# A change to a kernel

A Trainium2 kernel in raw Bass. Each change is traced through the code before it is run; then its result is given, and at the end why.

## The inputs

From the reference program:

~~~python
kernel_name = 'mk_adj_resnorm_d4_adj_64_3a7f29'
~~~

The reference program's inputs, by name, type and shape:

~~~text
x: float32 [3327, 64]
adj: float32 [3327, 3327]
L0_gnn_W: float32 [2, 128, 64]
L1_gnn_t: float32 [1]
L2_gnn_weight: float32 [64, 64]
L2_gnn_bias: float32 [64]
L3_gnn_W: float32 [64, 64]
L3_gnn_Theta: float32 [64, 64]
L3_gnn_Wq: float32 [64, 64]
L3_gnn_bq: float32 [64]
L3_gnn_Wv: float32 [64, 64]
L3_gnn_bv: float32 [64]
~~~

## The kernel

This version passes the check below. Parts that the changes do not touch are left out, as marked.

~~~python
from contextlib import ExitStack
import concourse.bass as bass
import numpy as np
from concourse import mybir
F32 = mybir.dt.float32
BF16 = mybir.dt.bfloat16
I16 = mybir.dt.int16
I8 = mybir.dt.int8
ALU = mybir.AluOpType
ACT = mybir.ActivationFunctionType
X = mybir.AxisListType.X
RMAX = bass.bass_isa.ReduceOp.max
RADD = bass.bass_isa.ReduceOp.add
N = 3327
D = 64
P = 128
NB = (N + P - 1) // P
NP = NB * P
HALF = NP // 2
HB = NB // 2
RING = 4
EARLY_RING = 8
BANK = 512
# ... lines 24 to 31 stand in the diff
HUGE = 1e30
NEIGHBOURS = 100
DECAY_SHIFT = 27
MARK = 1 << 14
THETA0, THETA_MAX, LAM = 0.000244, 0.0003, 0.1
EARLY_WEIGHTS = ["w0_agg", "w0_self", "w1_agg", "w1_self", "decay_w"]
# ... lines 38 to 41 left out
BASE = {}
_n = 0
for _name, _count in PASSES:
    BASE[_name] = _n
# ... lines 46 to 48 left out
DESCENDING = {"hop1"}
AGGS = ["hop0", "hop1", "ode", "decay", "edge0", "down0", "up0", "edge1", "down1", "up1"]
PRODUCTS = ["att0", "cos0", "att1", "cos1"]
# ... lines 52 to 63 left out
def steps_of(name):
    return 3 * RING if name.startswith("att") else RING
def piece_place(name, k, c):
    if name.startswith("att"):
        return (4 * k + c) % 3, 3
    return ((0, 2), (1, 2), (2, 5), (0, 3))[c] if k % 2 == 0 else ((1, 3), (2, 3), (0, 3), (1, 3))[c]
# ... lines 70 to 72 left out
def build_program(nc, adj, adj_t, x_nodes, x_feat, early_weights, late_weights, rows, bq, consts, decay_consts, x_kept, out):
    ctx = ExitStack()
    with ctx:
        def sb(name, cols, dt):
            return ctx.enter_context(nc.sbuf_tensor(name, [P, cols], dt))
        def sem(name):
            return ctx.enter_context(nc.semaphore(name))
# ... lines 80 to 83 left out
        pairs = sb("pairs", 2 * NP, F32)
        prod = [pairs[:, i * NP:(i + 1) * NP] for i in range(2)]
        agg_f = pairs[:, 0:HALF]
# ... lines 87 to 96 stand in the diff
            off[0] += words
            return a
# ... lines 99 to 128 stand in the diff
        decay_bias, value_bias, query_bias = rowt[:, 0:D], rowt[:, D:2 * D], rowt[:, 2 * D:2 * D + 1]
        cst = sb("cst", 2 * P + 2 * NB, F32)
        ident, twice = cst[:, 0:P], cst[:, P:2 * P]
        real, not_real = cst[:, 2 * P:2 * P + NB], cst[:, 2 * P + NB:2 * P + 2 * NB]
        ident_b = sb("ident_b", P, BF16)
        zeros_b = sb("zeros_b", P, BF16)
        ones_b = sb("ones_b", BANK, BF16)
# ... lines 136 to 138 left out
        small = {n: sb(n, NB, F32) for n in
                 ("mean", "var", "structural", "colsum", "imp", "comp", "blocked", "norm", "rnorm",
                  "conn", "node_z", "node_e", "dv", "edeg")}
        tiny = {n: sb(n, 1, F32) for n in ("pmax", "gmax", "ngmax", "psum_", "gsum", "thr", "query_shift")}
# ... lines 143 to 149 left out
        ps = ctx.enter_context(nc.psum_tensor("ps", [P, 8 * BANK], F32))
        def bank(b, cols=BANK, at=0):
            return ps[:, b * BANK + at:b * BANK + at + cols]
        def by_half(t):
# ... lines 154 to 171 stand in the diff
        early_loaded = [sem(f"early_loaded{i}") for i in range(EARLY_RING)]
        block_done = sem("block_done")
        stat_ready = sem("stat_ready")
        const_loaded = sem("const_loaded")
        consts_made = sem("consts_made")
        consts_cast = sem("consts_cast")
        evac_act = sem("evac_act")
        evac_dve = sem("evac_dve")
# ... lines 180 to 184 left out
        dve_chain = sem("dve_chain")
# ... lines 186 to 198 left out
        kept_read = sem("kept_read")
        proj_psum = sem("proj_psum")
        proj_read = sem("proj_read")
# ... lines 202 to 223 stand in the diff
        exp_done = sem("exp_done")
        rz_done = sem("rz_done")
        rz_ready = sem("rz_ready")
        row_cut = sem("row_cut")
        pruned = sem("pruned")
# ... lines 229 to 249 left out
        block = ctx.enter_context(nc.Block())
# ... lines 251 to 270 left out
        def slot_of(name, k):
            return place_of(name, k)[0]
        @block.sync
        def _(sp):
            sp.dma_start(xw[:, :], x_nodes).then_inc(const_loaded, 16)
            sp.dma_start(xt, x_feat).then_inc(const_loaded, 16)
            sp.dma_start(cst[:, :], consts).then_inc(const_loaded, 16)
            sp.dma_start(early_wt, early_weights).then_inc(const_loaded, 16)
# ... lines 279 to 285 stand in the diff
                def load(k, i):
                    n = BASE[name] + k
                    row = i * (-ring * P) + (NB - 1 - k) * P if down_rows else i * (ring * P) + k * P
                    row = row if isinstance(row, int) else sp.snap(row)
                    used = n + 1 + EARLY_RING - ring
                    sp.wait_ge(block_done, EARLY_RING + EARLY if name == "edge0" and k < 2 else i * ring + used)
                    slot, loaded, _ = place_of(name, k)
                    if quarter is None:
                        src, dst = source[bass.ds(row, P), :], slot[:, :]
                    else:
                        src = source[bass.ds(row, P), :].rearrange("p (h n) -> p h n", h=2)
                        src = src[:, :, quarter * QUART:(quarter + 1) * QUART]
                        dst = slot[:, 0:2 * QUART].rearrange("p (h n) -> p h n", h=2)
# ... lines 299 to 313 left out
            for it in range(2):
# ... lines 315 to 323 left out
                if it == 1:
                    sp.wait_ge(down_ready, 2)
                    sp.dma_start(xw[:, :], x_kept).then_inc(kept, 16)
                stream(f"up{it}", adj_t)
            sp.wait_ge(out_ready, 1)
            sp.dma_start(out, blocks3(cur[:, :])[:, :, :]).then_inc(stored, 16)
            sp.wait_ge(stored, 16)
        @block.gpsimd
        def _(pool):
            pool.memset(zeros_b[:, :], 0.0).then_inc(consts_made, 1)
            pool.memset(ones_b[:, :], 1.0).then_inc(consts_made, 1)
# ... lines 335 to 345 stand in the diff
                    pool.wait_ge(block_done, i * ring + (BASE[name] + k + EARLY_RING - 1))
                    at = i * (-ring * D) + (NB - 1 - k) * D if name in DESCENDING else i * (ring * D) + k * D
                    pool.tensor_copy(stat[:, k % 2 * D:(k % 2 + 1) * D], source[:, bass.ds(at, D)])\
                        .then_inc(stat_ready, 1)
                each_block(pool, copy, ring)
            def feed_decay(q):
                def copy(k, i):
                    pool.wait_ge(decay_used, i * EARLY_RING + (q * NB + k + 3))
                    at = i * (-EARLY_RING * 3 * D) + (NB - 1 - k) * 3 * D
                    pool.tensor_copy(stat3[k % 2], support3[:, bass.ds(at, 3 * D)]).then_inc(stat_ready, 1)
# ... lines 356 to 370 left out
            pool.wait_ge(support_ready, 1)
            feed_decay(0)
            feed_decay(1)
# ... lines 374 to 390 stand in the diff
                feed(f"down{it}", cur)
                pool.wait_ge(up_ready, it + 1)
                feed(f"up{it}", cur)
        @block.tensor
        def _(pe):
            pe.sem_inc(block_done, EARLY_RING)
            pe.sem_inc(piece_read, 5)
# ... lines 398 to 405 left out
            def mm(o, l, r, start=True, stop=True):
                return pe.matmul(o, l, r, start=start, stop=stop, skip_group_check=True)
            def aggregate(name, pruned_base=None, between=None):
                ring = ring_of(name)
                def step(k, i):
                    if pruned_base is None:
                        slot = landed(pe, name, k, i)
                    else:
                        slot = slot_of(name, k)
                        pe.wait_ge(pruned, i * ring + (pruned_base + k + 1))
                    pe.wait_ge(stat_ready, i * ring + (stats_before[name] + k + 1))
                    s = stat[:, k % 2 * D:(k % 2 + 1) * D]
                    for o, w in HALF_CHUNKS:
                        for h in range(2):
                            last = mm(ps[h * D:(h + 1) * D, o:o + w], s, slot[:, h * HALF + o:h * HALF + o + w],
                                      start=k == 0)
                    last.then_inc(block_done, 1)
# ... lines 423 to 429 stand in the diff
                with pe.Fori(0, (NB - first) // ring) as i:
                    for k in range(first, first + ring):
                        step(k, i)
            def fold(e, right, first=4, also=None):
                pe.wait_ge(evac_act, e + 1)
                pe.wait_ge(evac_dve, e + 1)
                return to_nodes(agg_f, right, first, also)
            def to_nodes(left, right, first, also=None):
                for b in range(HB):
                    o = ps[:, first * BANK + b * P:first * BANK + (b + 1) * P]
                    last = mm(o, left[:, b * P:(b + 1) * P], right, stop=also is None)
                    if also is not None:
                        last = mm(o, xt[:, b * P:(b + 1) * P], also, start=False)
                return last
            def to_features(source, first):
                for b in range(HB):
                    for h in range(2):
                        last = mm(ps[h * D:(h + 1) * D, first * BANK + b * P:first * BANK + (b + 1) * P],
                                  source[:, (h * HB + b) * D:(h * HB + b + 1) * D], ident)
                return last
            def on_both_partition_halves(left, right, h, first):
# ... lines 451 to 462 stand in the diff
            aggregate("hop0")
            fold(0, W["w0_agg"], also=W["w0_self"]).then_inc(folded, 1)
            features_round(1)
# ... lines 466 to 475 left out
            for q in range(2):
# ... lines 477 to 490 left out
                def step(k, i, last_block=False, q=q, marks=marks, own_bits=own_bits):
                    dw = decay[k % 2].bitcast(BF16)
                    for c, (o, w) in enumerate(QUART_CHUNKS):
# ... lines 494 to 502 left out
                        for part in range(3):
                            for s in range(2):
                                last = mm(ps[s * D:(s + 1) * D, (4 + 2 * q + c) * BANK:(4 + 2 * q + c) * BANK + w],
                                          stat3[k % 2][:, part * D:(part + 1) * D],
                                          dw[:, s * QUART + o:s * QUART + o + w], start=False)
                    last.then_inc(decay_used, 1)
# ... lines 509 to 514 left out
                with pe.Fori(0, NB // EARLY_RING) as i:
                    for k in range(EARLY_RING):
                        step(k, i)
# ... lines 518 to 549 stand in the diff
                        w = min(w, N - o)
# ... lines 551 to 592 stand in the diff
                                        ident)
                last.then_inc(colsum_t, 1)
            for it in range(2):
# ... lines 596 to 600 left out
                def between(k, it=it):
                    if k == 1:
                        on_both_partition_halves(W["query_w"], xt, 0, 4).then_inc(query_half, 1)
                    elif k == 5:
                        pe.wait_ge(query_f32, 2 * it + 1)
                        on_both_partition_halves(W["query_w"], xt, 1, 4).then_inc(query_half, 1)
# ... lines 607 to 645 stand in the diff
                pe.wait_ge(up_ready, it + 1)
                def turn(k, i, c, it=it):
                    o, w = HALF_CHUNKS[c]
                    if c == 0:
                        pe.wait_ge(col_ready, i * RING + (it * NB + k + 1))
                    pe.wait_ge(up_pruned, i * (4 * RING) + (4 * (it * NB + k) + c + 1))
                    for h in range(2):
                        for t in range(0, w, P):
                            last = mm(bank(4 + 2 * (c % 2) + h, P, t),
                                      sign_cols[k % 2][:, h * HALF + o + t:h * HALF + o + t + P], ident_b[:, :])
                    last.then_inc(signs_t, 1)
# ... lines 657 to 679 left out
        def _(act):
            def evac(n_done, e):
                act.wait_ge(block_done, EARLY_RING + n_done)
                act.activation(agg_f[:, 0:2 * BANK], ps[:, 0:2 * BANK], ACT.Copy).then_inc(evac_act, 1)
# ... lines 684 to 709 left out
            for q in range(2):
                def relu(k, i, q=q):
                    act.wait_ge(decay_used, i * EARLY_RING + (q * NB + k + 3))
                    for c, (o, w) in enumerate(QUART_CHUNKS):
                        act.wait_ge(tri_done, i * (4 * EARLY_RING) + (4 * (q * NB + k) + 2 * c + 1))
                        dst = decay[k % 2].bitcast(I16)[:, o:o + w]
                        act.activation(dst, bank(c, w), ACT.Relu).then_inc(relu_act, 1)
                each_block(act, relu, EARLY_RING)
# ... lines 718 to 745 stand in the diff
                                   accum_out=rowsum[:, k % 2:k % 2 + 1]).then_inc(exp_done, 1)
                each_block(act, lambda k, i: exps(k, i, 2 * it))
                def node_exp(r):
# ... lines 749 to 767 stand in the diff
                    act.wait_ge(row_cut, i * RING + (it * NB + k + 1))
# ... lines 769 to 775 stand in the diff
                root(small["dv"][:, :], small["node_z"][:, :], deg_sq, it + 1, deg_rt)
                evac(BASE[f"up{it}"], 5 + 3 * it)
                act.wait_ge(down_ready, it + 1)
                def columns(k, i):
                    act.wait_ge(signs_t, i * (4 * RING) + (4 * (it * NB + k) + 4))
                    at = i * (RING * P) + k * P
                    dst = sign_cols[k % 2].rearrange("p (b n) -> p b n", b=NB)
                    act.activation(dst, signs3[:, :, bass.ds(at, P)], ACT.Copy).then_inc(col_ready, 1)
# ... lines 784 to 788 left out
        def _(dve):
            links = [0]
            def link(ins):
                links[0] += 1
                ins.then_inc(dve_chain, 1)
                dve.wait_ge(dve_chain, links[0])
            def evac(n_done, cols=HALF - 2 * BANK):
                dve.wait_ge(block_done, EARLY_RING + n_done)
                dve.tensor_copy(agg_f[:, 2 * BANK:HALF], ps[:, 2 * BANK:HALF]).then_inc(evac_dve, 1)
# ... lines 798 to 801 left out
            def layernorm():
# ... lines 803 to 806 left out
                for h in range(2):
                    b = slice(h * HB, (h + 1) * HB)
                    dve.tensor_tensor(s[:, b], s[:, b], per_node(mean[:, :])[:, b], ALU.subtract).then_inc(centred, 1)
                for h in range(2):
                    b = slice(h * HB, (h + 1) * HB)
                    dve.wait_ge(squared, 2 * lns[0] + h + 1)
                    last = dve.tensor_reduce(mean[:, b], q[:, b], axis=X, op=ALU.add)
                link(last)
                dve.tensor_scalar(mean[:, :], mean[:, :], 1.0 / D, None, ALU.mult).then_inc(ln_var, 1)
                lns[0] += 1
                dve.wait_ge(ln_sd, lns[0])
                link(dve.reciprocal(small["var"][:, :], small["var"][:, :]))
# ... lines 819 to 826 stand in the diff
            dve.wait_ge(tanh_done, 1)
            link(dve.tensor_tensor(scr_a, scr_a, xw[:, :], ALU.add))
            layernorm().then_inc(x_ready, 1)
# ... lines 830 to 854 left out
            for q in range(2):
# ... lines 856 to 863 left out
                with dve.Fori(0, NB // EARLY_RING) as i:
                    for k in range(EARLY_RING):
                        dve.wait_ge(decay_used, i * EARLY_RING + (q * NB + k + 3))
# ... lines 867 to 872 left out
            dve.tensor_copy(agg_f[:, QUART:HALF], bank(6, QUART)).then_inc(evac_dve, 1)
            dve.wait_ge(folded, 4)
            dve.wait_ge(biased, 1)
            link(dve.tensor_tensor(by_half(scr_a), node_psum(0), by_half(scr_b), ALU.add))
# ... lines 877 to 892 stand in the diff
                    landed(dve, name, k, i * (steps // RING))
# ... lines 894 to 905 stand in the diff
                g, steps = PRODUCTS.index(name), steps_of(name)
                dve.wait_ge(piece_read, i * (4 * steps) + ((g * NB + k) * 4 + 4 + 5))
                one = slice(k % 2, k % 2 + 1)
                dve.tensor_reduce(negmax[:, one], max4[:, 4 * (k % 2):4 * (k % 2) + 4], axis=X, op=ALU.max, negate=True)\
                    .then_inc(negmax_ready, 1)
                if name.startswith("att"):
                    dve.memset(gates[:, 8 + k % 2:9 + k % 2], 0.0).then_inc(block_done, 1)
            def product_pass(name, scale, finish=None):
# ... lines 914 to 916 left out
                def block(k, i):
                    product_piece(name, k, i, 0)
                    if finish is not None:
                        scale(k - 1, i)
                    product_piece(name, k, i, 1)
                    if finish is None:
                        scale(k - 1, i)
                    product_piece(name, k, i, 2)
                    product_piece(name, k, i, 3)
                    product_max(name, k, i)
                    if finish is not None:
                        finish(k - 1, i)
# ... lines 929 to 939 left out
            def column_sums(g, dst):
                dve.wait_ge(colsum_t, g + 1)
                for h, rows_, cols, at in ((0, (0, 4), 3, 0), (1, (0, 2), 3, 12), (1, (2, 4), 4, 18)):
                    v = bank(6 + h).rearrange("p (s r z) -> p r s z", r=4, z=32)[:, rows_[0]:rows_[1], 0:cols, 0]
                    o = dst[:, at:at + (rows_[1] - rows_[0]) * cols].rearrange("p (r s) -> p r s", s=cols)
                    last = dve.tensor_copy(o, v)
                return last
            def node_softmax(r, threshold, dst):
                dve.tensor_reduce(tiny["pmax"][:, :], small["node_z"][:, :], axis=X, op=ALU.max).then_inc(part_max, 1)
                dve.wait_ge(all_max, r + 1)
                dve.tensor_scalar(tiny["ngmax"][:, :], tiny["gmax"][:, :], -1.0, None, ALU.mult).then_inc(soft_bias, 1)
                dve.wait_ge(all_sum, r + 1)
                link(dve.tensor_scalar(tiny["thr"][:, :], tiny["gsum"][:, :], threshold, None, ALU.mult))
                link(dve.tensor_scalar(dst, small["node_e"][:, :], tiny["thr"][:, :], None, ALU.is_ge))
            for it in range(2):
# ... lines 955 to 961 stand in the diff
                dve.tensor_copy(by_half(xw[:, :]), node_psum(4)).then_inc(proj_read, 1)
                dve.wait_ge(proj_read, it + 1)
                link(dve.tensor_tensor(scr_b, xw[:, :], xw[:, :], ALU.mult))
                link(dve.tensor_reduce(S["imp"], blocks3(scr_b), axis=X, op=ALU.add))
                dve.tensor_scalar(S["imp"], S["imp"], 1e-16, None, ALU.max).then_inc(struct_sq, 1)
# ... lines 967 to 980 stand in the diff
                    dve.wait_ge(rz_done, i * steps + (it * NB + k + 1))
# ... lines 982 to 993 stand in the diff
                link(dve.tensor_scalar(S["imp"], S["structural"], 0.5, None, ALU.mult))
                link(dve.scalar_tensor_tensor(out=S["imp"], in0=S["colsum"], scalar=0.5 / N, in1=S["imp"],
                                              op0=ALU.mult, op1=ALU.add))
                link(dve.tensor_tensor(S["imp"], S["imp"], real, ALU.mult))
# ... lines 998 to 1020 stand in the diff
                    at = bass.ds(i * RING + k, 1)
                    dve.scalar_tensor_tensor(out=cut[:, one], in0=rowsum[:, one], scalar=th_edge,
                                             in1=S["blocked"][:, at], op0=ALU.mult, op1=ALU.add).then_inc(row_cut, 1)
                def prune(k, i):
                    one = slice(k % 2, k % 2 + 1)
                    at = bass.ds(i * RING + k, 1)
                    slot = slot_of(f"cos{it}", k)
                    dve.wait_ge(row_cut, i * RING + (it * NB + k + 1))
                    dve.scalar_tensor_tensor(out=slot[:, 0:N], in0=prod[k % 2][:, 0:N], scalar=cut[:, one],
                                             in1=slot[:, 0:N], op0=ALU.is_ge, op1=ALU.mult,
                                             accum_out=S["conn"][:, at]).then_inc(pruned, 1)
# ... lines 1032 to 1086 left out
def kernel(x, adj, L0_gnn_W, L1_gnn_t, L2_gnn_weight, L2_gnn_bias, L3_gnn_W, L3_gnn_Theta, L3_gnn_Wq, L3_gnn_bq,
# ... lines 1088 to 1092 left out
    def nodes(a):
        return np.ascontiguousarray(a.reshape(NB, P, -1).transpose(1, 0, 2).reshape(P, -1))
    x, adj = f(x), f(adj)
    xp = np.zeros((NP, D), np.float32)
# ... lines 1097 to 1102 stand in the diff
        t = np.zeros((P, P), np.float32)
        t[:D, :D] = t[D:, D:] = m
        return t
    early = np.concatenate([twice_diagonal(m) for m in
                            (w0[0, :D], w0[0, D:], w0[1, :D], w0[1, D:], f(L2_gnn_weight))], 1)
    late = np.concatenate([twice_diagonal(m) for m in (f(L3_gnn_W), f(L3_gnn_Theta), f(L3_gnn_Wv))]
                          + [np.tile(f(L3_gnn_Wq), (2, 2))], 1)
# ... lines 1110 to 1112 left out
    twice = np.tile(np.eye(D, dtype=np.float32), (2, 2))
    real = np.ones((P, NB), np.float32)
    real[N - (NB - 1) * P:, NB - 1] = 0
    consts = np.concatenate([eye, twice, real, np.where(real > 0, 0, -HUGE).astype(np.float32)], 1)
# ... lines 1117 to 1123 stand in the diff
    args = [nc.dram_tensor(n, a.shape, F32, kind="ExternalInput").ap() for n, a in arrays.items()]
    kept = nc.dram_tensor("x_kept", (P, NB * D), F32, kind="Internal").ap()
    out = nc.dram_tensor("out", (P, NB, D), F32, kind="ExternalOutput").ap()
# ... lines 1127 to 1130 left out
~~~

## The check

Each version is built for the chip and then run in the instruction-level simulator with its race detector on. The run must end, and the outputs must be finite and agree with the reference within bounds. A version can fail by a data race, a semaphore race, a deadlock, NaN or inf, wrong values, a read of memory that it has not written, or a refusal by the build. The simulator fills memory that was never written with NaN and refuses most reads of bytes that still belong to an earlier tile.

## Change 1, to the kernel above

~~~diff
--- before.py
+++ after.py
@@ -24,8 +24,7 @@
 HALF_CHUNKS = [(o, min(BANK, HALF - o)) for o in range(0, HALF, BANK)]
 QUART = HALF // 2
 QUART_CHUNKS = [(o, min(BANK, QUART - o)) for o in range(0, QUART, BANK)]
-PIECE = NP // 4
-PIECES = [(o, min(PIECE, NP - o)) for o in range(0, NP, PIECE)]
+PIECE = HALF // 4
 ROW_CHUNKS = [(3 * P * c, 3 * P) for c in range(6)] + [(18 * P, 4 * P), (22 * P, 4 * P)]
 LO, HI = slice(0, D), slice(D, P)
 LN_EPS = 1e-5
@@ -87,10 +86,9 @@
         col_rows = pairs[:, HALF:HALF + 2 * BANK]
         xw = sb("xw", NB * D, F32)
         cur = sb("cur", NB * D, F32)
-        right12 = sb("right12", NP, BF16)
-        right21 = sb("right21", NP, BF16)
-        right31 = sb("right31", NP, BF16)
-        cos13 = cur[:, :].bitcast(BF16)
+        hats = sb("hats", NP + HALF, F32)
+        hat_left, hat_right = hats[:, 0:NP], hats[:, NP:NP + HALF]
+        early_b, late_b, decay_b = (hats[:, i * HALF:(i + 1) * HALF].bitcast(BF16) for i in range(3))
         off = [0]
         def work(words):
             a = arena[:, off[0]:off[0] + words]
@@ -99,30 +97,22 @@
         xt = work(HALF)
         scr_a = work(NB * D)
         scr_b = work(NB * D)
-        full = work(NP)
-        rest = work(NP)
-        part1 = work(NP // 2).bitcast(BF16)
-        part2 = work(NP // 2).bitcast(BF16)
-        part3 = work(NP // 2).bitcast(BF16)
-        query12 = work(NP // 2).bitcast(BF16)
-        query13 = work(NP // 2).bitcast(BF16)
+        query = work(NP)
+        edge_right = work(HALF)
+        diagonals = work(HALF).bitcast(BF16)
         assert off[0] <= NB * NP // 4
         early_slots = slots + [arena[:, NB * NP // 4 - i * NP:NB * NP // 4 - (i - 1) * NP]
                                for i in range(1, EARLY_RING - RING + 1)]
-        hat12, hat21 = (full[:, i * NP // 2:(i + 1) * NP // 2].bitcast(BF16) for i in range(2))
-        hat31, hat13 = (rest[:, i * NP // 2:(i + 1) * NP // 2].bitcast(BF16) for i in range(2))
-        diagonals = part1
-        mask_row = part2
-        support3 = full.bitcast(BF16)[:, 0:NB * 3 * D]
+        support3 = query.bitcast(BF16)[:, 0:NB * 3 * D]
         nbr = [pairs[:, HALF + i * QUART:HALF + (i + 1) * QUART].bitcast(BF16) for i in range(4)]
         decay = [pairs[:, HALF + (4 + i) * QUART:HALF + (5 + i) * QUART] for i in range(2)]
-        tri = right31[:, 0:P]
-        rest_tri = right31[:, P:2 * P]
-        start_bits = right31[:, 2 * P:3 * P]
-        stat3 = [right31[:, (3 + 2 * i) * P:(3 + 2 * i) * P + 3 * D] for i in range(2)]
-        sign_cols = [right12[:, :], right21[:, :]]
+        tri = decay_b[:, 0:P]
+        rest_tri = decay_b[:, P:2 * P]
+        start_bits = decay_b[:, 2 * P:3 * P]
+        stat3 = [decay_b[:, (3 + 2 * i) * P:(3 + 2 * i) * P + 3 * D] for i in range(2)]
+        sign_cols = [early_b, late_b]
         wt = sb("wt", len(LATE_WEIGHTS) * P, F32)
-        early_wt = right12[:, :].bitcast(F32)[:, 0:len(EARLY_WEIGHTS) * P]
+        early_wt = hats[:, 0:len(EARLY_WEIGHTS) * P]
         W = {n: t[:, i * P:(i + 1) * P] for names, t in ((EARLY_WEIGHTS, early_wt), (LATE_WEIGHTS, wt))
              for i, n in enumerate(names)}
         rowt = sb("rowt", 2 * D + 1, F32)
@@ -154,18 +144,16 @@
             return t.rearrange("p (h b d) -> p h b d", h=2, d=D)
         def node_psum(first):
             return ps[:, first * BANK:first * BANK + NB * D].rearrange("p (b h d) -> p h b d", h=2, d=D)
-        def halves_psum():
-            return ps[:, :].rearrange("p (h n) -> p h n", h=2)[:, :, 0:HALF]
-        def two(t):
-            return t.rearrange("p (h n) -> p h n", h=2)
         def per_node(t):
             return t.unsqueeze(2).to_broadcast([P, NB, D])
         def per_node4(t):
             return t.rearrange("p (h b) -> p h b", h=2).unsqueeze(3).to_broadcast([P, 2, HB, D])
         def per_feature4(t):
             return t.unsqueeze(1).unsqueeze(1).to_broadcast([P, 2, HB, D])
-        def stacked(t):
-            return t.rearrange("p (b c d) -> p b c d", c=2, d=D)
+        def pieces3(t, c):
+            return t[:, 0:NP].rearrange("p (h n) -> p h n", h=2)[:, :, c * PIECE:(c + 1) * PIECE]
+        def pieces_psum(buf):
+            return ps[:, 2 * buf * BANK:2 * (buf + 1) * BANK].rearrange("p (h n) -> p h n", h=2)[:, :, 0:PIECE]
         def blocks3(t):
             return t.rearrange("p (b d) -> p b d", d=D)
         slot_loaded = [sem(f"slot_loaded{i}") for i in range(RING)]
@@ -202,22 +190,15 @@
         struct_sq = sem("struct_sq")
         struct_done = sem("struct_done")
         query_f32 = sem("query_f32")
-        parts = sem("parts")
-        cut_act = sem("cut_act")
-        stack_act = sem("stack_act")
-        cut_ready = sem("cut_ready")
-        pool_chain = sem("pool_chain")
-        hat_parts = sem("hat_parts")
-        turned = sem("turned")
-        turned_dve = sem("turned_dve")
-        turned_act = sem("turned_act")
+        shift_ready = sem("shift_ready")
+        hat_ready = sem("hat_ready")
+        hat_psum = sem("hat_psum")
+        hat_copied = sem("hat_copied")
         diagonal_ready = sem("diagonal_ready")
         mask_psum = sem("mask_psum")
-        mask_ready = sem("mask_ready")
         right_ready = sem("right_ready")
         query_half = sem("query_half")
         value_psum = sem("value_psum")
-        dup_psum = sem("dup_psum")
         piece_ready = sem("piece_ready")
         piece_read = sem("piece_read")
         negmax_ready = sem("negmax_ready")
@@ -279,7 +260,7 @@
             sp.dma_start(wt[:, :], late_weights).then_inc(const_loaded, 16)
             sp.dma_start(rowt[:, 0:2 * D], rows).then_inc(const_loaded, 16)
             sp.dma_start(rowt[:, 2 * D:2 * D + 1], bq).then_inc(const_loaded, 16)
-            sp.dma_start(full[:, 0:2 * P], decay_consts).then_inc(const_loaded, 16)
+            sp.dma_start(query[:, 0:2 * P], decay_consts).then_inc(const_loaded, 16)
             def stream(name, source, quarter=None):
                 ring = ring_of(name)
                 down_rows = quarter is not None or name in DESCENDING
@@ -335,11 +316,6 @@
             pool.memset(ones32[:, :], 1.0).then_inc(consts_made, 1)
             pool.memset(start_bits, -float(MARK - NEIGHBOURS * P) / P).then_inc(consts_made, 1)
             pool.memset(eps_t[:, :], LN_EPS).then_inc(consts_made, 1)
-            steps = [0]
-            def linked(ins):
-                steps[0] += 1
-                ins.then_inc(pool_chain, 1)
-                pool.wait_ge(pool_chain, steps[0])
             def feed(name, source):
                 ring = ring_of(name)
                 def copy(k, i):
@@ -374,17 +350,6 @@
             for it in range(2):
                 pool.wait_ge(value_ready, it + 1)
                 feed(f"edge{it}", scr_a)
-                pool.wait_ge(cut_ready, 2 * it + 2)
-                hat = blocks3(scr_a)
-                p1, p2, p3 = stacked(hat12)[:, :, 0], stacked(hat12)[:, :, 1], stacked(hat31)[:, :, 0]
-                linked(pool.tensor_tensor(hat, blocks3(cur[:, :]), per_node(small["rnorm"][:, :]), ALU.mult))
-                linked(pool.tensor_copy(p1, hat))
-                linked(pool.tensor_tensor(hat, hat, p1, ALU.subtract))
-                linked(pool.tensor_copy(p2, hat))
-                linked(pool.tensor_tensor(p3, hat, p2, ALU.subtract))
-                for dst, part, src in ((hat21, 0, p2), (hat21, 1, p1), (hat31, 1, p1), (hat13, 0, p1), (hat13, 1, p3)):
-                    last = pool.tensor_copy(stacked(dst)[:, :, part], src)
-                last.then_inc(hat_parts, 1)
                 node_softmax(2 * it)
                 node_softmax(2 * it + 1)
                 pool.wait_ge(down_ready, it + 1)
@@ -423,7 +388,7 @@
                 if between is None:
                     each_block(pe, step, ring)
                     return
-                first = 10
+                first = 22
                 for k in range(first):
                     step(k, 0)
                     between(k)
@@ -451,12 +416,6 @@
                 for o, w in HALF_CHUNKS:
                     last = mm(bank(first, w, o), left[h * D:(h + 1) * D, :], right[h * D:(h + 1) * D, o:o + w])
                 return last
-            def to_stack(source, half, first):
-                dst = ps[:, first * BANK:(first + 2) * BANK].bitcast(BF16)
-                for b in range(HB):
-                    at = (half * HB + b) * P
-                    last = pe.transpose(dst[:, b * P:(b + 1) * P], source[:, at:at + P], ident_b[:, :])
-                last.then_inc(turned, 1)
             def features_round(r):
                 pe.wait_ge(x_ready, r)
                 to_features(cur[:, :], 0).then_inc(xt_psum, 1)
@@ -518,32 +477,26 @@
                 step(NB - 2, 0)
                 step(NB - 1, 0, last_block=True)
             fold(3, ident, first=0).then_inc(folded, 1)
-            def product(name, left12, left13, before_sums=None, after_sums=None):
-                it = PRODUCTS.index(name) // 2
-                steps = steps_of(name)
+            def product(name, left, right):
                 g = PRODUCTS.index(name)
-                sums = name.startswith("att")
+                it, sums = g // 2, name.startswith("att")
                 for b in (6, 7):
                     mm(bank(b), zeros_b[:, :], ones_b[:, :])
-                def piece(k, i, c):
-                    at = i * (steps * P) + k * P
-                    o, w = PIECES[c]
+                def piece(k, c):
                     buf, ago = piece_place(name, k, c)
                     if not sums and k == 0:
-                        pe.wait_ge(right_ready, 2 * it + c // 2 + 1)
-                    pe.wait_ge(piece_read, i * (steps * 4) + ((g * NB + k) * 4 + c + 1 - ago + 5))
-                    for n, (left, right) in enumerate(((left12, right12), (left12, right21), (left13, right31))):
-                        for s in range(0, w, BANK):
-                            v = min(BANK, w - s)
-                            last = mm(bank(2 * buf, v, s), left[:, bass.ds(at, P)], right[:, o + s:o + s + v],
-                                      start=n == 0)
+                        pe.wait_ge(right_ready, 2 * it + (1 if c == 0 else 2))
+                    pe.wait_ge(piece_read, (g * NB + k) * 4 + c + 1 - ago + 5)
+                    for h, side in enumerate((LO, HI)):
+                        last = mm(bank(2 * buf + h, PIECE), left[side, k * P:(k + 1) * P],
+                                  right[side, c * PIECE:(c + 1) * PIECE])
                     last.then_inc(piece_ready, 1)
-                def columns(k, i):
+                def columns(k):
                     if sums:
-                        pe.wait_ge(rz_ready, i * steps + (g // 2 * NB + k + 1))
+                        pe.wait_ge(rz_ready, it * NB + k + 1)
                         moving, s = prod[k % 2], rz32[:, k % 2 * 32:(k % 2 + 1) * 32]
                     else:
-                        pe.wait_ge(pruned, i * RING + (g // 2 * 2 * NB + k + 1))
+                        pe.wait_ge(pruned, it * 2 * NB + k + 1)
                         moving, s = slot_of(name, k), ones32[:, :]
                     for c, (o, w) in enumerate(ROW_CHUNKS):
                         r = c % 4
@@ -551,42 +504,31 @@
                         last = mm(ps[32 * r:32 * r + 32, (6 + c // 4) * BANK:(6 + c // 4) * BANK + w], s,
                                   moving[:, o:o + w], start=False)
                     last.then_inc(product_free if sums else block_done, 1)
-                    return last
                 for k in range(2):
                     for c in range(4):
-                        piece(k, 0, c)
+                        piece(k, c)
                 if sums:
-                    with pe.Fori(0, NB // steps) as i:
-                        for k in range(2, 2 + steps):
-                            piece(k, i, 0)
-                            columns(k - 2, i)
-                            piece(k, i, 1)
-                            piece(k, i, 2)
-                            piece(k, i, 3)
+                    for k in range(2, NB):
+                        piece(k, 0)
+                        columns(k - 2)
+                        piece(k, 1)
+                        piece(k, 2)
+                        piece(k, 3)
                 else:
-                    def block(k, i, last_block=False):
-                        piece(k, i, 3)
-                        if not last_block:
-                            piece(k + 1, i, 0)
-                            piece(k + 1, i, 1)
-                        columns(k - 2, i)
-                        if not last_block:
-                            piece(k + 1, i, 2)
                     for c in range(3):
-                        piece(2, 0, c)
-                    with pe.Fori(0, NB // RING - 1) as i:
-                        for k in range(2, 2 + RING):
-                            block(k, i)
-                    for k in range(NB - RING, NB):
-                        block(k, 0, last_block=k == NB - 1)
-                columns(NB - 2, 0)
-                if before_sums is not None:
-                    pe.wait_ge(piece_read, (g + 1) * NB * 4 + 5)
-                    before_sums()
-                columns(NB - 1, 0)
+                        piece(2, c)
+                    for k in range(2, NB):
+                        piece(k, 3)
+                        if k + 1 < NB:
+                            piece(k + 1, 0)
+                            piece(k + 1, 1)
+                        columns(k - 2)
+                        if k + 1 < NB:
+                            piece(k + 1, 2)
+                columns(NB - 2)
+                columns(NB - 1)
+                pe.wait_ge(piece_read, (g + 1) * NB * 4 + 5)
                 mm(bank(5, 1), zeros_b[:, :], ones_b[:, 0:1]).then_inc(colsum_psum, 1)
-                if after_sums is not None:
-                    after_sums()
                 pe.wait_ge(colsum_sbuf, g + 1)
                 for t in range(8):
                     last = pe.transpose(ps[:, 6 * BANK + t * P:6 * BANK + (t + 1) * P], col_rows[:, t * P:(t + 1) * P],
@@ -607,39 +549,28 @@
                     elif k == 9:
                         pe.wait_ge(query_f32, 2 * it + 2)
                         to_nodes(xt, W["hyper_w"], 4).then_inc(proj_psum, 1)
+                    elif k == 13:
+                        pe.wait_ge(proj_read, it + 1)
+                        pe.wait_ge(hat_ready, it + 1)
+                        to_features(scr_b, 4).then_inc(hat_psum, 1)
+                    elif k == 16:
+                        pe.wait_ge(hat_copied, 3 * it + 1)
+                        on_both_partition_halves(twice, hat_right, 0, 4).then_inc(hat_psum, 1)
+                    elif k == 19:
+                        pe.wait_ge(hat_copied, 3 * it + 2)
+                        on_both_partition_halves(twice, hat_right, 1, 4).then_inc(hat_psum, 1)
                 aggregate(f"edge{it}", between=between)
                 pe.wait_ge(evac_act, 5 + 3 * it)
                 pe.wait_ge(evac_dve, 5 + 3 * it)
-                pe.wait_ge(proj_read, it + 1)
+                pe.wait_ge(hat_copied, 3 * it + 3)
+                product(f"att{it}", query, edge_right)
+                pe.wait_ge(diagonal_ready, it + 1)
                 for h in range(2):
-                    last = on_both_partition_halves(twice, agg_f, h, 4 * h)
-                last.then_inc(dup_psum, 1)
-                pe.wait_ge(cut_ready, 2 * it + 2)
-                def first_stack(it=it):
-                    pe.wait_ge(hat_parts, it + 1)
-                    to_stack(hat12, 0, 0)
-                    to_stack(hat12, 1, 2)
-                def second_stack(it=it):
-                    to_stack(hat21, 0, 4)
-                    pe.wait_ge(turned_dve, 4 * it + 1)
-                    to_stack(hat21, 1, 0)
-                product(f"att{it}", query12, query13, first_stack, second_stack)
-                pe.wait_ge(turned_dve, 4 * it + 2)
-                to_stack(hat31, 0, 2)
-                pe.wait_ge(turned_act, 4 * it + 1)
-                to_stack(hat31, 1, 4)
-                pe.wait_ge(turned_act, 4 * it + 2)
-                to_stack(hat13, 0, 0)
-                pe.wait_ge(turned_act, 4 * it + 3)
-                to_stack(hat13, 1, 2)
-                for h, (first, taken, n) in enumerate(((4, turned_act, 4), (0, turned_dve, 4))):
-                    pe.wait_ge(diagonal_ready, 2 * it + h + 1)
-                    pe.wait_ge(taken, 4 * it + n)
                     for o, w in HALF_CHUNKS:
-                        last = mm(bank(first, w, o), ones_b[:, 0:P], diagonals[:, h * HALF + o:h * HALF + o + w])
-                    last.then_inc(mask_psum, 1)
-                pe.wait_ge(mask_ready, 2 * it + 2)
-                product(f"cos{it}", right12, cos13)
+                        last = mm(ps[h * D:(h + 1) * D, o:o + w], ones_b[:, 0:D],
+                                  diagonals[:, h * HALF + o:h * HALF + o + w])
+                last.then_inc(mask_psum, 1)
+                product(f"cos{it}", hat_left, hat_right)
                 aggregate(f"down{it}", pruned_base=(2 * it + 1) * NB)
                 fold(5 + 3 * it, ident).then_inc(folded, 1)
                 name = f"up{it}"
@@ -718,28 +649,20 @@
             act.wait_ge(decay_used, 4 + 2 * NB)
             act.activation(agg_f[:, 0:QUART], bank(4, QUART), ACT.Copy).then_inc(evac_act, 1)
             layernorm_root()
-            def first_parts(n, stacks):
-                act.wait_ge(cut_act, n)
-                for dst, side in stacks:
-                    last = act.activation(dst[side, :], part1[side, :], ACT.Copy)
-                last.then_inc(stack_act, 1)
             for it in range(2):
                 features(2 + it)
-                act.wait_ge(parts, it + 1)
+                act.wait_ge(shift_ready, it + 1)
                 for h in range(2):
                     act.wait_ge(query_half, 2 * it + h + 1)
-                    act.activation(full[:, h * HALF:(h + 1) * HALF], bank(4, HALF), ACT.Identity,
+                    act.activation(query[:, h * HALF:(h + 1) * HALF], bank(4, HALF), ACT.Identity,
                                    bias=tiny["query_shift"][:, :], scale=D ** -0.5).then_inc(query_f32, 1)
-                act.wait_ge(query_f32, 2 * it + 2)
-                act.activation(part1, full, ACT.Copy).then_inc(cut_act, 1)
-                first_parts(2 * it + 1, ((query12, LO), (query13, LO)))
                 root(small["structural"][:, :], small["imp"][:, :], struct_sq, it + 1, struct_done)
                 root(small["norm"][:, :], small["rnorm"][:, :], norm_sq, it + 1, norm_rt)
-                evac(BASE[f"att{it}"], 4 + 3 * it)
-                act.wait_ge(dup_psum, it + 1)
-                act.wait_ge(cut_ready, 2 * it + 1)
-                act.activation(two(part1), halves_psum(), ACT.Copy).then_inc(cut_act, 1)
-                first_parts(2 * it + 2, ((right12, LO), (right21, HI), (right31, HI)))
+                for n, dst in enumerate((hat_right, hat_left[:, 0:HALF], hat_left[:, HALF:NP])):
+                    act.wait_ge(hat_psum, 3 * it + n + 1)
+                    act.activation(dst, bank(4, HALF), ACT.Copy).then_inc(hat_copied, 1)
+                act.wait_ge(block_done, EARLY_RING + BASE[f"att{it}"])
+                act.activation(edge_right[:, 0:2 * BANK], ps[:, 0:2 * BANK], ACT.Copy).then_inc(evac_act, 1)
                 def exps(k, i, g):
                     act.wait_ge(negmax_ready, i * RING + (g * NB + k + 1))
                     act.activation(prod[k % 2][:, 0:N], prod[k % 2][:, 0:N], ACT.Exp, bias=negmax[:, k % 2:k % 2 + 1],
@@ -749,19 +672,7 @@
                     act.wait_ge(soft_bias, r + 1)
                     act.activation(small["node_e"][:, :], small["node_z"][:, :], ACT.Exp, bias=tiny["ngmax"][:, :],
                                    accum_out=tiny["psum_"][:, :]).then_inc(part_sum, 1)
-                def take(dst, h, first, n):
-                    act.wait_ge(turned, 8 * it + n)
-                    act.activation(dst[:, h * HALF:(h + 1) * HALF], ps[:, first * BANK:(first + 2) * BANK].bitcast(BF16)
-                                   [:, 0:HALF], ACT.Copy).then_inc(turned_act, 1)
-                take(right21, 0, 4, 3)
-                take(right21, 1, 0, 4)
-                take(right31, 0, 2, 5)
                 node_exp(2 * it)
-                take(right31, 1, 4, 6)
-                for h in range(2):
-                    act.wait_ge(mask_psum, 2 * it + h + 1)
-                    act.activation(mask_row[:, h * HALF:(h + 1) * HALF], bank(4 - 4 * h, HALF), ACT.Copy)\
-                        .then_inc(mask_ready, 1)
                 def exp_and_sign(k, i):
                     g = 2 * it + 1
                     exps(k, i, g)
@@ -769,7 +680,6 @@
                     at = i * (RING * NP) + k * NP
                     act.activation(signs[:, bass.ds(at, N)], prod[k % 2][:, 0:N], ACT.Sign,
                                    bias=cut[:, k % 2:k % 2 + 1], scale=-1.0).then_inc(product_free, 1)
-                act.wait_ge(turned, 8 * it + 8)
                 act.wait_ge(right_ready, 2 * it + 2)
                 each_block(act, exp_and_sign)
                 node_exp(2 * it + 1)
@@ -819,8 +729,8 @@
                 return dve.tensor_tensor(blocks3(cur[:, :]), s, per_node(small["var"][:, :]), ALU.mult)
             dve.wait_ge(const_loaded, 8 * 16)
             dve.tensor_copy(ident_b[:, :], ident).then_inc(consts_cast, 1)
-            dve.tensor_copy(tri, full[:, 0:P]).then_inc(consts_cast, 1)
-            dve.tensor_copy(rest_tri, full[:, P:2 * P]).then_inc(consts_cast, 1)
+            dve.tensor_copy(tri, query[:, 0:P]).then_inc(consts_cast, 1)
+            dve.tensor_copy(rest_tri, query[:, P:2 * P]).then_inc(consts_cast, 1)
             evac(BASE["hop1"])
             features(0)
             evac(BASE["ode"])
@@ -877,16 +787,6 @@
             link(layernorm())
             dve.tensor_scalar(cur[:, (NB - 1) * D:NB * D], cur[:, (NB - 1) * D:NB * D], real[:, NB - 1:NB], None,
                               ALU.mult).then_inc(x_ready, 1)
-            def cut_parts(source, as_halves, stacks, n):
-                dve.wait_ge(cut_act, n)
-                shape = two if as_halves else (lambda t: t)
-                link(dve.tensor_tensor(shape(rest), source, shape(part1), ALU.subtract))
-                link(dve.tensor_copy(part2, rest))
-                link(dve.tensor_tensor(part3, rest, part2, ALU.subtract))
-                dve.wait_ge(stack_act, n)
-                for dst, side, src in stacks:
-                    last = dve.tensor_copy(dst[side, :], src[side, :])
-                last.then_inc(cut_ready, 1)
             def product_piece(name, k, i, c):
                 g, steps = PRODUCTS.index(name), steps_of(name)
                 if c == 0:
@@ -894,12 +794,10 @@
                     dve.wait_ge(product_free, i * steps + (g * NB + k + 1))
                     if name.startswith("cos") and k >= 2:
                         dve.wait_ge(pruned, i * steps + ((g - 1) * NB + k - 1))
-                o, w = PIECES[c]
-                w = min(w, N - o)
                 dve.wait_ge(piece_ready, i * (4 * steps) + ((g * NB + k) * 4 + c + 1))
                 dve.memset(gates[:, 4 * (k % 2) + c:4 * (k % 2) + c + 1], 0.0)
-                dve.tensor_tensor_reduce(out=prod[k % 2][:, o:o + w], in0=bank(2 * piece_place(name, k, c)[0], w),
-                                         in1=slot_of(name, k)[:, o:o + w], scale=1.0, scalar=-3.0e38, op0=ALU.mult,
+                dve.tensor_tensor_reduce(out=pieces3(prod[k % 2], c), in0=pieces_psum(piece_place(name, k, c)[0]),
+                                         in1=pieces3(slot_of(name, k), c), scale=1.0, scalar=-3.0e38, op0=ALU.mult,
                                          op1=ALU.max, accum_out=max4[:, 4 * (k % 2) + c:4 * (k % 2) + c + 1])\
                     .then_inc(piece_read, 1)
             def product_max(name, k, i):
@@ -955,7 +853,7 @@
                 th_comp, th_edge, th_node = thresholds(it)
                 S = {n: t[:, :] for n, t in small.items()}
                 features(2 + it)
-                dve.tensor_scalar(tiny["query_shift"][:, :], query_bias, D ** -0.5, None, ALU.mult).then_inc(parts, 1)
+                dve.tensor_scalar(tiny["query_shift"][:, :], query_bias, D ** -0.5, None, ALU.mult).then_inc(shift_ready, 1)
                 dve.wait_ge(value_psum, it + 1)
                 dve.tensor_tensor(by_half(scr_a), node_psum(0), per_feature4(value_bias), ALU.add).then_inc(value_ready, 1)
                 dve.wait_ge(proj_psum, it + 1)
@@ -967,14 +865,13 @@
                 link(dve.tensor_tensor(scr_b, cur[:, :], cur[:, :], ALU.mult))
                 link(dve.tensor_reduce(S["rnorm"], blocks3(scr_b), axis=X, op=ALU.add))
                 dve.tensor_scalar(S["rnorm"], S["rnorm"], 1e-16, None, ALU.max).then_inc(norm_sq, 1)
-                cut_parts(full, False, ((query12, HI, part2), (query13, HI, part3)), 2 * it + 1)
                 dve.wait_ge(norm_rt, it + 1)
                 link(dve.tensor_scalar(S["rnorm"], S["norm"], 1e-8, None, ALU.max))
                 link(dve.reciprocal(S["rnorm"], S["rnorm"]))
-                evac(BASE[f"att{it}"])
-                dve.wait_ge(dup_psum, it + 1)
-                cut_parts(halves_psum(), True, ((right12, HI, part2), (right21, LO, part2), (right31, LO, part3)),
-                          2 * it + 2)
+                dve.tensor_tensor(blocks3(scr_b), blocks3(cur[:, :]), per_node(S["rnorm"]), ALU.mult)\
+                    .then_inc(hat_ready, 1)
+                dve.wait_ge(block_done, EARLY_RING + BASE[f"att{it}"])
+                dve.tensor_copy(edge_right[:, 2 * BANK:HALF], ps[:, 2 * BANK:HALF]).then_inc(evac_dve, 1)
                 def weigh(k, i, steps=steps_of(f"att{it}")):
                     dve.wait_ge(exp_done, i * steps + (2 * it * NB + k + 1))
                     dve.reciprocal(row_rz[:, k % 2:k % 2 + 1], rowsum[:, k % 2:k % 2 + 1]).then_inc(rz_done, 1)
@@ -982,12 +879,6 @@
                     dve.tensor_scalar(rz32[:, k % 2 * 32:(k % 2 + 1) * 32], ones32[:, :], row_rz[:, k % 2:k % 2 + 1],
                                       real[:, bass.ds(i * steps + k, 1)], ALU.mult, ALU.mult).then_inc(rz_ready, 1)
                 product_pass(f"att{it}", weigh)
-                def take(dst, h, first, n):
-                    dve.wait_ge(turned, 8 * it + n)
-                    dve.tensor_copy(dst[:, h * HALF:(h + 1) * HALF],
-                                    ps[:, first * BANK:(first + 2) * BANK].bitcast(BF16)[:, 0:HALF]).then_inc(turned_dve, 1)
-                take(right12, 0, 0, 1)
-                take(right12, 1, 2, 2)
                 column_rows(2 * it)
                 link(column_sums(2 * it, S["colsum"]))
                 dve.wait_ge(struct_done, it + 1)
@@ -998,23 +889,17 @@
                 link(dve.tensor_tensor(S["node_z"], S["imp"], not_real, ALU.add))
                 node_softmax(2 * it, th_comp, S["comp"])
                 link(dve.tensor_scalar(S["blocked"], S["comp"], -HUGE, HUGE, ALU.mult, ALU.add))
-                for h in range(2):
-                    nodes_ = diagonals[:, h * HALF:(h + 1) * HALF].rearrange("p (b n) -> p b n", n=P)
-                    dve.tensor_tensor(nodes_, ident_b[:, :].unsqueeze(1).to_broadcast([P, HB, P]),
-                                      S["comp"][:, h * HB:(h + 1) * HB].unsqueeze(2).to_broadcast([P, HB, P]), ALU.mult)\
-                        .then_inc(diagonal_ready, 1)
+                dve.tensor_tensor(diagonals.rearrange("p (b n) -> p b n", n=P),
+                                  ident_b[:, :].unsqueeze(1).to_broadcast([P, NB, P]),
+                                  S["comp"].unsqueeze(2).to_broadcast([P, NB, P]), ALU.mult).then_inc(diagonal_ready, 1)
+                dve.wait_ge(mask_psum, it + 1)
+                part = slice(0, 2 * BANK)
+                dve.tensor_tensor(hat_right[:, part], ps[:, part], hat_right[:, part], ALU.mult).then_inc(right_ready, 1)
+                part = slice(2 * BANK, HALF)
+                link(dve.tensor_tensor(hat_right[:, part], ps[:, part], hat_right[:, part], ALU.mult))
+                dve.tensor_copy(hat_right[HI, HALF - 1:HALF], hat_right[HI, HALF - 2:HALF - 1]).then_inc(right_ready, 1)
                 if it == 0:
                     dve.wait_ge(kept_read, 1)
-                take(cos13, 0, 0, 7)
-                take(cos13, 1, 2, 8)
-                dve.wait_ge(turned_act, 4 * it + 4)
-                dve.wait_ge(turned_dve, 4 * it + 4)
-                for h in range(2):
-                    dve.wait_ge(mask_ready, 2 * it + h + 1)
-                    part = slice(h * HALF, (h + 1) * HALF)
-                    for stack in (right12, right21, right31):
-                        last = dve.tensor_tensor(stack[:, part], stack[:, part], mask_row[:, part], ALU.mult)
-                    last.then_inc(right_ready, 1)
                 def cut_of(k, i):
                     dve.wait_ge(exp_done, i * RING + ((2 * it + 1) * NB + k + 1))
                     one = slice(k % 2, k % 2 + 1)
@@ -1097,6 +982,8 @@
     xp[:N] = x
     ap = np.zeros((NP, NP), np.float32)
     ap[:N, :N] = adj
+    ap_t = np.ascontiguousarray(ap.T)
+    ap[:N, N] = adj[:, N - 1]
     x_feat = np.ascontiguousarray(xp.T.reshape(D, 2, HALF).transpose(1, 0, 2).reshape(P, HALF))
     w0 = f(L0_gnn_W)
     def twice_diagonal(m):
@@ -1117,7 +1004,7 @@
     later = np.tri(P, P, -1, dtype=np.float32)
     tri = -P * later + MARK * eye
     decay_consts = np.concatenate([tri, -P - tri], 1)
-    arrays = {"adj": ap, "adj_t": np.ascontiguousarray(ap.T), "x_nodes": nodes(xp), "x_feat": x_feat,
+    arrays = {"adj": ap, "adj_t": ap_t, "x_nodes": nodes(xp), "x_feat": x_feat,
               "early_weights": early, "late_weights": late, "rows": rows, "bq": bq, "consts": consts, "decay_consts": decay_consts}
     arrays = {n: np.ascontiguousarray(a) for n, a in arrays.items()}
     nc = bacc.Bacc("TRN2", target_bir_lowering=False, num_devices=1)
~~~

### Trace

1. The hunks, in order.
 - `PIECE = HALF // 4`. NB = 26, NP = 3328, HALF = 1664, so PIECE = 416. A piece is now two strips of 416.
 - `hats` (NP+HALF = 4992 fp32 words) replaces `right12/21/31`; `early_b`, `late_b` and `decay_b` are its bf16 thirds, each 3328 bf16 wide.
 - Arena: `query`, `edge_right` and `diagonals` replace `full`, `rest`, `part*` and `query1*`. `support3` lies in `query`.
 - Views `pieces3` and `pieces_psum`; the semaphores are renamed or removed.
 - sp: `decay_consts` goes to `query`. pool: the hat splitting is removed.
 - pe: `first = 22`; fp32 products of contraction 64; the loops are unrolled; `between` gains k = 13, 16, 19.
 - act: copies of hats and `edge_right`. dve: `hat_ready`, mask and column copy.
 - host: `ap[:N, N] = adj[:, N-1]`, with `adj_t` taken before it.

2. Space. The old three bf16 rows are 3 × 6656 = 19968 bytes per partition; `hats` is 4992 × 4 = 19968 bytes. The sum is equal. In the arena, the old words from `full` on were 2 × 3328 + 5 × 1664 = 14976; the new are 3328 + 1664 + 1664 = 6656. The arena is not enlarged, and the assert is looser.

3. Layout of the views. `diagonals` is 1664 words as bf16 = 3328 columns, NB × 128. `support3` takes 26 × 192 = 4992 bf16 of 6656. `early_wt` is 5 × 128 = 640 words inside the first third of `hats`. `stat3[1]` ends at 5 × 128 + 192 = 832 bf16, inside `decay_b`. Does the early-weight region overlap `decay_b`? Words 0 to 640 against 3328 onward: no.

4. PSUM for pieces. `pieces_psum(buf)` covers banks 2·buf and 2·buf+1, viewed h=2 by 512, cut to 416. The matmul writes `bank(2 * buf + h, PIECE)`, at most 416 columns in one bank. `buf` is 0, 1 or 2, so banks 0 to 5; the column sums stay in banks 6 and 7. `pieces3(t, c)` takes columns h·1664 + c·416. Slots are NP wide for `t[:, 0:NP]`, and each prod is NP wide. The two sides agree.

5. Meaning of the product. `left[side, k*P:(k+1)*P]` has 64 partitions × 128 and `right[side, ...]` has 64 × 416, both starting at 0 or 64. `to_features` gives h on partitions h·64 with node block h·13+b, so `right` HI holds nodes 1664 onward. `left` must hold all nodes on both halves. `on_both_partition_halves(twice, t, h, 4)` multiplies `twice[h*D:(h+1)*D, :]` (64 × 128, two identities) by `t[h half]`, giving all 128 partitions the same half. `hat_left[:, 0:HALF]` and `[:, HALF:NP]` therefore fill correctly. `query` is built from `tile(Wq, (2, 2))` likewise. Both matmuls have `start=True`, so each piece overwrites. The two row-tile matmuls (rows 0-63, rows 64-127) write different banks, 2·buf and 2·buf+1. The Trainium skill's PSUM page warns of different row tiles in one bank; a later reuse of that bank is by the same h, and behind `piece_read`. `columns` with K = 128 targets banks 6 and 7.

6. `on_both_partition_halves` for h = 0 and then h = 1 both write banks 4 to 7 with different row tiles. The second waits on `hat_copied` 3·it+2, which ACT raises after reading the first. The query calls are likewise separated by `query_f32`. Ordered.

7. The mask product: `mm(ps[h * D:(h + 1) * D, o:o + w], ones_b[:, 0:D], diagonals[...])`. Each output column is the sum over the partitions of ident times comp, that is comp of that node, on 64 partitions. HALF_CHUNKS are 512, 512, 512, 128, in banks 0 to 3. Before it PE waits `diagonal_ready` it+1. Banks 0 to 3 held att pieces, read by DVE; the product waited `piece_read` for (g+1)·NB·4+5 before the `colsum_psum` matmul. Bank 5 receives one column for `colsum_psum`, and it is outside 0 to 3. The mask comes after the column transposes, which wait `colsum_sbuf`. No clash.

8. Mask and cos overlap. The cos product writes buffers 0 to 2 (banks 0 to 5) while DVE may still read the mask in banks 0 to 3. `piece` for k == 0 waits `right_ready` 2·it+1 for c = 0 and 2·it+2 for the rest. Even-k buffers are 0, 2, 2, 0 for c = 0, 1, 2, 3. Piece (0,0) goes to banks 0 and 1 after the first increment, whose DVE instruction read `ps[:, 0:1024]`, banks 0 and 1. The second DVE part reads banks 2 and 3, and piece (0,0) does not touch those. Piece (0,0) reads `hat_right[side, 0:416]`, within `part` 0:1024, complete. Pieces c ≥ 1 read up to column 1664 after the second increment. Closed. Is the piece buffer map right for `ago`? Place lists for k even: (0,2),(1,2),(2,5),(0,3). So c = 1 is buffer 1, c = 2 is buffer 2. For k odd: 1, 2, 0, 1.

9. That reading corrects the "0, 2, 2, 0" of step 8: the buffers are the first entries, 0, 1, 2, 0. The conclusion stands, as c = 1 (banks 2 and 3) waits the second increment. Check `ago`. Sequence: 0,1,2,0 | 1,2,0,1 | 0,1,2,0. Piece (0,3), buffer 0: previous is index 0, ago 3. (1,0), index 4, buffer 1: previous index 1, ago 3. (1,1), index 5, buffer 2: previous 2, ago 3. (1,2), index 6: previous 3, ago 3. (1,3), index 7: previous 4, ago 3. (2,0), index 8, buffer 0: previous 6, ago 2. (2,1), index 9, buffer 1: previous 7, ago 2. (2,2), index 10, buffer 2: previous 5, ago 5. (2,3), index 11: previous 8, ago 3. The wait value is index + 1 − ago + 5, with 5 preset. Correct. For g's first pieces the value reaches back to the earlier product, whose reads are all done.

10. Unrolled loop order. att: k from 2 to 25, then `columns(24)` and `columns(25)`; `columns(k - 2)` covers 0 to 23. cos: (2,0..2), then for each k piece (k,3), then the next block's pieces; at k = 25 no further ones; columns to 23, then 24 and 25. The order matches the old `block`. Could the cos order deadlock? `product_max`, `cut_of` and `prune` on DVE lag one block, as before. `columns` for cos waits `pruned` it·2·NB + k + 1, the same expression. Waits that became Python constants have i = 0 with absolute k; steps·i + k equals absolute k. Equal.

11. `prod` as the output: DVE now writes all of 0:NP, where formerly `w = min(w, N - o)` left column 3327 out. So padded column N goes into the max: the product there is hat_right at node 3327 times slot column N. For att, edge_right at padded node 3327 times `ap[:N, N] = adj[:, N-1]`. For the row maximum to equal the max over N columns, the padded column must duplicate column N-1 or be no greater. For cos the line `dve.tensor_copy(hat_right[HI, HALF - 1:HALF], hat_right[HI, HALF - 2:HALF - 1])` makes node 3327 copy node 3326, and the slot copy of column N equals column N-1, so the value duplicates. For att, edge_right at 3327 is the aggregate of column N of adj, and `ap` column N duplicates column N-1, so the edge output duplicates. Both adjust the max to no change. Exps run on 0:N only.

12. Does the cos slot's column N stay a duplicate, and do other streams suffer? Streams from `adj` with column N nonzero: the aggregates give a nonzero feature for node 3327. hop0/hop1/ode/edge0/down use adj or adj_t; `stream(f"up{it}", adj_t)` uses the clean one, the others' sources are in omitted lines. A polluted pad node would then be a stationary row for the next pass, multiplying adj row N, which is zero (`ap[:N, N]` sets rows below N only). adj_t row N is zero as it was taken earlier. So pollution cannot reach real nodes by aggregation. Decay quarter passes: a column N in the decay stream affects output column N only; per-column neighbour ranking is by column. Node softmax excludes the pad through `not_real`, and the pad's x is zeroed before `x_ready` by `real[:, NB-1:NB]`. cos prune writes `slot[:, 0:N]` and leaves column N unpruned; the down aggregate then gives a pad column value only. Degree sums over ROW_CHUNKS do not take column N (`w = min(w, N - o)`), and the pad degree is finite.

13. The column sums for att use `moving = prod[k % 2]`, but with `w = min(w, N - o)` they leave out column N, which `exps` (0:N) does not overwrite. It now holds the raw masked score. `colsum` at the pad is finite anyway; `S["imp"]` is multiplied by `real`, then added to `not_real`. Finite times zero is zero. Row pads (rows ≥ N, block 25 partition 127): that row of adj is zero, so scores are 0; exp(0) sums N; the `real` factor in rz32 removes it. For hat_left at the pad node, norm is max(·, 1e-8), so finite. Closed.

14. The hat chain. `hat_ready` write: `tensor_tensor(blocks3(scr_b), cur · rnorm)` follows `link(reciprocal(rnorm))`. scr_b's earlier reader, `link(tensor_reduce(...))`, is complete by link. PE at k == 13 waits `proj_read` and `hat_ready`, reads scr_b by `to_features(scr_b, 4)`, then `hat_psum`. Banks 4 to 7 there were last read by DVE at `proj_read`. ACT copies to `hat_right`, count 3·it+1; PE at k == 16 reads it, and so on. Deadlock? DVE needs struct and norm roots from ACT, and ACT needs `struct_sq` and `norm_sq`, in order before the hat loop. ACT then takes `hat_psum`, before its edge evacuation. PE blocks within `aggregate` at k = 13 on items which need only `proj_psum` from k = 9. No cycle.

15. Fori count with first = 22: (26 − 22) // 4 = 1 trip, k = 22 to 25. 22 mod RING = 2; within a pass the ring slot depends on k mod 4, and step uses k in range, i·4 added. `stat` parity k % 2 holds. Complete.

16. Overwriting `hats` in round 0: `early_b` and `late_b` serve as sign_cols in up; `decay_b` as tri and stat3. ACT copies to `hat_right` (words 3328 on) after edge0 k = 13, long after decay. `hat_left` overwrites early_wt: EARLY_WEIGHTS are used up to decay. In round 1, `hat_left` overwrites sign_cols of up0, read by PE before edge1. Pool's stat3 writes belong to decay. ACT's writes to `query` overlap `support3`, whose readers finished before. Closed.

17. `diagonals` and `edge_right` in the arena: are they under early slots or the signs? The arena is NB·NP/4 words; `signs` is written by ACT at cos in the arena with bytes presumably NB·NP, hence over `xt`, `scr_a`, `query` and `diagonals`. ACT's `exp_and_sign` waits `right_ready` 2·it+2, which follows `mask_psum`, so `diagonals`, `query` and `edge_right` are read. hat operands now live in `hats`, outside. `scr_b` is read by hat_psum earlier. Early slots end at the arena's end, used before edge0; the k<2 edge0 wait is special-cased. New work areas start earlier: words 1664·3 = 4992 to 11648 of 21632; early slots begin at 21632 − 4·3328 = 8320. `query` is 4992:8320, `edge_right` 8320:9984, `diagonals` 9984:11648. `support3` in `query` ends at 8320, just free of early slots. `edge_right` is written after edge0, when early slots are drained. Closed.

18. New DVE operands. `tensor_tensor(hat_right, ps, hat_right)`: one PSUM input. The column copy starts at partition 64 with one input, after `link`. The first mask instruction has no link but touches columns 0:1024, disjoint. HI partition end: node 3327 is HALF − 1 in HI. In the second trip, hat_right is rebuilt by ACT after cos0. cos mask over `S["comp"]` reads by link chain. `per_node` is still used.

19. Cross-engine check: ACT evacuates banks 0 and 1 and DVE banks 2 and 3 to `edge_right`; PE waits `evac_act` 5+3·it and `evac_dve` 5+3·it before `product`; the zeroing of banks 6 and 7 waits `hat_copied` 3·it+3. `pmax` comparisons: fp32 rounding replaces a three-part split, so values do not worsen. The `cur` buffer no longer hosts cos13, so the x values survive; `kept_read` waits still hold.

20. Weighing. The riskiest access is the full-width read of column N, closed by `ap[:N, N] = adj[:, N - 1]` and the copy into `hat_right[HI, HALF - 1:HALF]`. The second is cos piece (0,0) against the mask reader, closed by the split `right_ready`. Omitted lines (arena `signs`, other streams) leave some doubt. The forecast is a pass.

Verdict before the run: it passes the check (chance of passing: 77 in 100).

### Result

The version passed the check.

## Why change 1 passed

A near version failed with a data race:

~~~text
PsumBankConflict: PSUM bank conflict (core 0): PE WRITE(ps) and the earlier DVE READ(ps) both use PSUM bank 1, partitions 0-31, and nothing orders them: the earlier instruction is DVE instruction #652 and engine PE is only synchronized with DVE instructions through #651.
Prior Instruction I-8632 : DVE TensorTensor out=[dt.float32@hats_set+4160:[[4992, 128], [1, 832]]] in=[dt.float32@ps_set+832:[[4096, 128], [1, 832]], dt.float32@hats_set+4160:[[4992, 128], [1, 832]]] op=AluOpType.mult  update:S[dve_chain]++1
[cut]
~~~

From that version to this one:

~~~diff
--- before.py
+++ after.py
@@ -486,5 +486,5 @@
                     buf, ago = piece_place(name, k, c)
                     if not sums and k == 0:
-                        pe.wait_ge(right_ready, 2 * it + c // 2 + 1)
+                        pe.wait_ge(right_ready, 2 * it + (1 if c == 0 else 2))
                     pe.wait_ge(piece_read, (g * NB + k) * 4 + c + 1 - ago + 5)
                     for h, side in enumerate((LO, HI)):
@@ -894,7 +894,7 @@
                                   S["comp"].unsqueeze(2).to_broadcast([P, NB, P]), ALU.mult).then_inc(diagonal_ready, 1)
                 dve.wait_ge(mask_psum, it + 1)
-                part = slice(0, 2 * PIECE)
+                part = slice(0, 2 * BANK)
                 dve.tensor_tensor(hat_right[:, part], ps[:, part], hat_right[:, part], ALU.mult).then_inc(right_ready, 1)
-                part = slice(2 * PIECE, HALF)
+                part = slice(2 * BANK, HALF)
                 link(dve.tensor_tensor(hat_right[:, part], ps[:, part], hat_right[:, part], ALU.mult))
                 dve.tensor_copy(hat_right[HI, HALF - 1:HALF], hat_right[HI, HALF - 2:HALF - 1]).then_inc(right_ready, 1)
~~~

The tightest place is the overlap of the mask with the first cos pieces. PE writes the mask to banks 0 to 3 and DVE multiplies it into `hat_right` in two instructions, while cos pieces already refill those banks. Piece (0,0) writes banks 0 and 1, and piece (0,1) banks 2 and 3.

In this version the split is `slice(0, 2 * BANK)`, columns 0 to 1023, so the first instruction reads exactly banks 0 and 1 and the second, 1024 to 1663, banks 2 and 3. The wait `2 * it + (1 if c == 0 else 2)` lets only piece (0,0) start after the first increment.

The near version split at `2 * PIECE` = 832. The message names the second mask multiply, reading `ps_set+832`: its columns 832 to 1023 lie in bank 1. PE was synchronized only through #651, likely the first multiply, so the PE write (likely piece (0,0), side HI) was unordered. `c // 2 + 1` also gave c = 1 the first increment, so banks 2 and 3 would have been exposed as well (not run with the new split alone).

The rule comes from the message and from the Trainium skill's PSUM page: two engines on one bank and quadrant must be ordered, whatever the columns.

On a chip. No chip run of this version is shown, and a pass in the simulator leaves that open.

The trace in hindsight. The forecast was right. Step 8, with the buffers corrected in step 9, decided it: the split follows banks, and c ≥ 1 waits for the second increment.

Step 8's "0, 2, 2, 0" is false; the buffers are 0, 1, 2, 0, as step 9 says. Step 10's "`product_max`, `cut_of` and `prune` on DVE lag one block" is false for the first: the call is `product_max(name, k, i)`. Step 17's "`support3` in `query` ends at 8320" is false: 4992 bf16 are 2496 words, so it ends at 7488; `query` ends at 8320.

Steps 11 and 12 rest on stream sources left out, and step 17 guesses at the size of `signs`. The pass settles those doubts for the simulator.

To carry over. When a PSUM result is consumed in parts so that matmuls may refill it early, put the split on a bank boundary, and check for each early write that its wait covers every reader of the banks it writes, not only the operand columns it reads.
